# Graph layers: four y staging buffers and four turned-h buffers in rotation, and a reordering of root and bias accumulation in PSUM

A Trainium2 kernel in raw Bass, reviewed for correctness before it was run.

## The reference

~~~python
import numpy as np
import jax
import jax.numpy as jnp
def _softmax(x, axis=-1):
    return jax.nn.softmax(x, axis=axis)
def _gelu(x):
    return jax.nn.gelu(x, approximate=True)
def _silu(x):
    return jax.nn.silu(x)
def _sigmoid(x):
    return jax.nn.sigmoid(x)
def _layernorm(x, axis=-1, eps=1e-05):
    m = jnp.mean(x, axis=axis, keepdims=True)
    v = jnp.var(x, axis=axis, keepdims=True)
    return (x - m) / jnp.sqrt(v + eps)
def _scatter_add(tgt, idx, src, axis=0):
    return tgt.at[idx].add(src)
def _segment_sum(src, seg, n):
    return jax.ops.segment_sum(src, seg, n)
kernel_name = 'mk_gnn_resnorm_d2_gnn_r32_40d893'
def setup_inputs(seed: int=0):
    np.random.seed(seed)
    _w = jnp.asarray
    def _rec_inputs():
        import jax
        import jax.numpy as jnp
        _gk = jax.random.key(seed)
        x = -0.0003713 + 1 * jax.random.normal(jax.random.fold_in(_gk, 1), (3125, 128), jnp.float32)
        src = jax.random.randint(jax.random.fold_in(_gk, 2), (100000,), 0, 3125, jnp.int32)
        dst = jnp.minimum((3125 * jax.random.uniform(jax.random.fold_in(_gk, 3), (100000,)) ** 2.0).astype(jnp.int32), 99999)
        _o = jnp.argsort(dst, stable=True)
        src = src[_o]
        dst = dst[_o]
        edge_attr_64 = -5.16925e-05 + 1.00005 * jax.random.normal(jax.random.fold_in(_gk, 11), (100000, 64), jnp.float32)
        edge_type_8 = jax.random.randint(jax.random.fold_in(_gk, 13), (100000,), 0, 8, jnp.int32)
        return (x, src, dst, edge_attr_64, edge_type_8)
    x, src, dst, edge_attr_64, edge_type_8 = _rec_inputs()
    def _L0_gnn_setup():
        import jax, jax.numpy as jnp
        import numpy as np
        N_NODES = 3125
        N_EDGES = 50000
        IN_CH = 128
        OUT_CH = 128
        EDGE_DIM = 64
        key = jax.random.key(seed)
        ks = jax.random.split(key, 7)
        x = jax.random.normal(ks[0], (N_NODES, IN_CH), dtype=jnp.float32)
        edge_index = jax.random.randint(ks[1], (2, N_EDGES), 0, N_NODES, dtype=jnp.int64)
        edge_attr = jax.random.normal(ks[2], (N_EDGES, EDGE_DIM), dtype=jnp.float32)
        lim1 = 1.0 / np.sqrt(IN_CH)
        W_lin = jax.random.uniform(ks[3], (IN_CH, OUT_CH), minval=-lim1, maxval=lim1, dtype=jnp.float32)
        b_lin = jax.random.uniform(ks[4], (OUT_CH,), minval=-lim1, maxval=lim1, dtype=jnp.float32)
        lim2 = 1.0 / np.sqrt(EDGE_DIM)
        W_edge = jax.random.uniform(ks[5], (EDGE_DIM, OUT_CH), minval=-lim2, maxval=lim2, dtype=jnp.float32)
        b_edge = jax.random.uniform(ks[6], (OUT_CH,), minval=-lim2, maxval=lim2, dtype=jnp.float32)
        return {'x': x, 'edge_index': edge_index, 'edge_attr': edge_attr, 'W_lin': W_lin, 'b_lin': b_lin, 'W_edge': W_edge, 'b_edge': b_edge}
    _L0_gnn_all = _L0_gnn_setup()
    _L0_gnn_in = {k: v for k, v in _L0_gnn_all.items() if k in ('W_lin', 'b_lin', 'W_edge', 'b_edge')}
    del _L0_gnn_all
    def _L1_gnn_setup():
        import jax, jax.numpy as jnp
        import numpy as np
        N = 3125
        E = 18750
        R = 8
        F = 128
        H = 128
        def rgcn_conv(x, src, dst, etype, W, root, bias):
            n, r = (x.shape[0], W.shape[0])
            msg = x[src]
            seg = dst * r + etype
            sums = jax.ops.segment_sum(msg, seg, num_segments=n * r)
            cnt = jax.ops.segment_sum(jnp.ones((src.shape[0],), dtype=x.dtype), seg, num_segments=n * r)
            h = (sums / jnp.maximum(cnt, 1.0)[:, None]).reshape(n, r, -1)
            return jnp.einsum('nrf,rfo->no', h, W) + x @ root + bias
        key = jax.random.key(seed)
        ks = jax.random.split(key, 12)
        s = 0.05
        x = jax.random.normal(ks[0], (N, F), dtype=jnp.float32)
        edge_index = jax.random.randint(ks[1], (2, E), 0, N, dtype=jnp.int64)
        edge_type = jnp.sort(jax.random.randint(ks[2], (E,), 0, R, dtype=jnp.int64))
        return {'x': x, 'edge_index': edge_index, 'edge_type': edge_type, 'W1': jax.random.normal(ks[3], (R, F, H), dtype=jnp.float32) * s, 'root1': jax.random.normal(ks[4], (F, H), dtype=jnp.float32) * s, 'b1': jax.random.normal(ks[5], (H,), dtype=jnp.float32) * s, 'W2': jax.random.normal(ks[6], (R, H, H), dtype=jnp.float32) * s, 'root2': jax.random.normal(ks[7], (H, H), dtype=jnp.float32) * s, 'b2': jax.random.normal(ks[8], (H,), dtype=jnp.float32) * s, 'W3': jax.random.normal(ks[9], (R, H, H), dtype=jnp.float32) * s, 'root3': jax.random.normal(ks[10], (H, H), dtype=jnp.float32) * s, 'b3': jax.random.normal(ks[11], (H,), dtype=jnp.float32) * s}
    _L1_gnn_all = _L1_gnn_setup()
    _L1_gnn_in = {k: v for k, v in _L1_gnn_all.items() if k in ('W1', 'root1', 'b1', 'W2', 'root2', 'b2', 'W3', 'root3', 'b3')}
    del _L1_gnn_all
    return {'x': x, 'src': src, 'dst': dst, 'edge_attr_64': edge_attr_64, 'edge_type_8': edge_type_8, 'L0_gnn_W_lin': _L0_gnn_in['W_lin'], 'L0_gnn_b_lin': _L0_gnn_in['b_lin'], 'L0_gnn_W_edge': _L0_gnn_in['W_edge'], 'L0_gnn_b_edge': _L0_gnn_in['b_edge'], 'L1_gnn_W1': _L1_gnn_in['W1'], 'L1_gnn_root1': _L1_gnn_in['root1'], 'L1_gnn_b1': _L1_gnn_in['b1'], 'L1_gnn_W2': _L1_gnn_in['W2'], 'L1_gnn_root2': _L1_gnn_in['root2'], 'L1_gnn_b2': _L1_gnn_in['b2'], 'L1_gnn_W3': _L1_gnn_in['W3'], 'L1_gnn_root3': _L1_gnn_in['root3'], 'L1_gnn_b3': _L1_gnn_in['b3']}
def reference(x, src, dst, edge_attr_64, edge_type_8, L0_gnn_W_lin, L0_gnn_b_lin, L0_gnn_W_edge, L0_gnn_b_edge, L1_gnn_W1, L1_gnn_root1, L1_gnn_b1, L1_gnn_W2, L1_gnn_root2, L1_gnn_b2, L1_gnn_W3, L1_gnn_root3, L1_gnn_b3):
    import jax
    import jax.numpy as jnp
    def _L0_gnn_ref(x, edge_index, edge_attr, W_lin, b_lin, W_edge, b_edge):
        import jax, jax.numpy as jnp
        import numpy as np
        N_NODES = 3125
        N_EDGES = 50000
        IN_CH = 128
        OUT_CH = 128
        EDGE_DIM = 64
        h = x @ W_lin + b_lin
        row, col = (edge_index[0], edge_index[1])
        x_j = h[col]
        msg = x_j + (edge_attr @ W_edge + b_edge)
        aggr = jax.ops.segment_sum(msg, row, num_segments=h.shape[0])
        return jax.nn.relu(aggr)
    def _L1_gnn_ref(x, edge_index, edge_type, W1, root1, b1, W2, root2, b2, W3, root3, b3):
        import jax, jax.numpy as jnp
        import numpy as np
        N = 3125
        E = 18750
        R = 8
        F = 128
        H = 128
        def rgcn_conv(x, src, dst, etype, W, root, bias):
            n, r = (x.shape[0], W.shape[0])
            msg = x[src]
            seg = dst * r + etype
            sums = jax.ops.segment_sum(msg, seg, num_segments=n * r)
            cnt = jax.ops.segment_sum(jnp.ones((src.shape[0],), dtype=x.dtype), seg, num_segments=n * r)
            h = (sums / jnp.maximum(cnt, 1.0)[:, None]).reshape(n, r, -1)
            return jnp.einsum('nrf,rfo->no', h, W) + x @ root + bias
        src, dst = (edge_index[0], edge_index[1])
        u = jax.nn.relu(rgcn_conv(x, src, dst, edge_type, W1, root1, b1))
        u = jax.nn.relu(rgcn_conv(u, src, dst, edge_type, W2, root2, b2))
        return rgcn_conv(u, src, dst, edge_type, W3, root3, b3)
    edge_index = jnp.stack([src, dst])
    x = _layernorm(x + _L0_gnn_ref(x, edge_index, edge_attr_64, L0_gnn_W_lin, L0_gnn_b_lin, L0_gnn_W_edge, L0_gnn_b_edge), axis=-1)
    x = _layernorm(x + _L1_gnn_ref(x, edge_index, edge_type_8, L1_gnn_W1, L1_gnn_root1, L1_gnn_b1, L1_gnn_W2, L1_gnn_root2, L1_gnn_b2, L1_gnn_W3, L1_gnn_root3, L1_gnn_b3), axis=-1)
    return x
_drawn_inputs = setup_inputs
def setup_inputs(seed=0):
    import zlib
    import numpy as np
    out = dict(_drawn_inputs(seed))
    spreads = {}
    factors = {}
    for name, (base, spread) in spreads.items():
        noise = np.random.default_rng([zlib.crc32(name.encode()), seed]).standard_normal(out[name].shape)
        drawn = base * np.exp(spread * noise) if base else spread * noise
        out[name] = jnp.asarray(drawn.astype(out[name].dtype))
    for name, factor in factors.items():
        out[name] = (out[name] * factor).astype(out[name].dtype)
    return out
~~~

## The kernel before

This version passed the check below.

Parts that the change does not touch are left out, as marked.

~~~python
from contextlib import ExitStack
import concourse.bass as bass
from concourse import mybir
F32 = mybir.dt.float32
F16 = mybir.dt.float16
I32 = mybir.dt.int32
ALU = mybir.AluOpType
ACT = mybir.ActivationFunctionType
AX = mybir.AxisListType
ET = mybir.EngineType
P = 128
D = 128
EA = 64
R = 8
EPS = 1e-5
CH = 8
CLAMPED = "a count of window starts at or before the tile, less one, cannot leave 0..NW-1"
def ds(start, size):
    return bass.ds(start, size)
def gnn_resnorm(nc, x, src, dst, edge_attr, edge_type, W_lin, b_lin, W_edge, b_edge, W1, root1, b1,
                W2, root2, b2, W3, root3, b3, out):
    N = x.shape[0]
    E = src.shape[0]
    NW = -(-N // P)
    LAST = N - (NW - 1) * P
    COLS = -(-E // (P * CH * 2)) * CH * 2
    FULL = E - (P - 1) * COLS
    EC = COLS // CH
    TC = -(-(E // P + NW) // CH)
    TILES = TC * CH
    HT = TILES // 2
    HC = COLS // 2
    SLOTS = TILES * P
    EA1 = EA + 1
    SUM = D + EA1
    META = 3
    ZB = 8
    SPARE = TILES - (E + P - 1) // P
    PAY = EA + META
    FREE = 4095
    FREE_WIN = FREE >> 7
    CB = 11
    NB = 4
    LEAD = 14
    PACE = COLS * NB // (EC - LEAD) // NB * NB
# ... lines 46 to 50 left out
    with ctx:
        def sb(name, shape, dt=F32):
            return ctx.enter_context(nc.sbuf_tensor(name, shape, dt))
        def sem(name):
            return ctx.enter_context(nc.semaphore(name))
        slot_rows = nc.dram_tensor("slot_rows", [SLOTS + NW * P + COLS, PAY], F32).ap()
        slot_blocks = slot_rows.rearrange("(b r) f -> b (r f)", r=P // ZB)
        y_table = [nc.dram_tensor(f"y_table{l}", [NW * P * R, D], F32).ap() for l in range(3)]
# ... lines 59 to 110 left out
        slot_lo = sb("slot_lo", [P, TILES])
        slot_type = sb("slot_type", [P, TILES])
        slot_w = sb("slot_w", [P, TILES])
        inv_cnt = sb("inv_cnt", [P, NW * R])
        sel_t = sb("sel_t", [P, CH * R])
        sel_tw = sb("sel_tw", [P, CH * R])
        w_sum = sb("w_sum", [P, CH])
        last_slots = sb("last_slots", [P, CH * (D + PAY)])
        idx_st = sb("idx_st", [P, NB, CH], I32)
        stats = sb("stats", [P, NW * 6])
        mv = sb("mv", [P, NW * 2])
        rstd = sb("rstd", [P, NW])
        late_a = in_win[:, :].bitcast(F32)
        late_b = count_to[:, :].bitcast(F32)
        sel_f = late_a[:, 0:2048].rearrange("p (b k m) -> p b k m", b=2, k=CH)
        sel_sT = late_a[:, 2048:3072].rearrange("p (b m) -> p b m", b=2)
        sel_s = late_a[:, 3072:4096].bitcast(F16).rearrange("p (b k m) -> p b k m", b=2, k=CH)
        CS = CH * (D + PAY)
        slots = [late_a[:, 4096 + b * CS:4096 + (b + 1) * CS] for b in range(NB - 1)] + [last_slots[:, :]]
        slots = [s.rearrange("p (k f) -> p k f", k=CH) for s in slots]
        rows = late_a[:, 4096:6144].rearrange("p (b k f) -> p b k f", b=2, k=CH)
        h = late_a[:, 6144:6144 + NW * D]
        sort_h = late_a[:, 4096:4096 + NB * (4 * P + TILES + NW * R) // 2].bitcast(F16)
        cuts = [0]
        for width in (P, 2 * P, TILES, P, NW * R):
            cuts.append(cuts[-1] + NB * width)
        sel_lo, sel_lo_hi, sel_hi, sel_dst, sel_wt = (
            sort_h[:, a:z].rearrange("p (b m) -> p b m", b=NB) for a, z in zip(cuts, cuts[1:]))
        assert 4096 + (NB - 1) * CS <= 9344 and 4096 + cuts[-1] // 2 <= 9344
        sums = late_b[:, 0:NW * SUM]
        kept_hT = late_b[:, 0:NW * P]
        y_st = late_b[:, NW * D:NW * D + 2 * R * D].rearrange("p (b f) -> p b f", b=2)
        hT = late_b[:, NW * D + 2 * R * D:NW * D + 2 * R * D + 4 * P].rearrange("p (b f) -> p b f", b=2)
        nodes = late_b[:, 5760:5760 + NW * D]
        assert NW * D + 2 * R * D + 4 * P == 5760 and 5760 + NW * D <= NW * COLS // 2
        win_st = late_a[:, 9344:9344 + 2 * SUM].rearrange("p (b f) -> p b f", b=2)
        assert 6144 + NW * D == 9344 and 9344 + 2 * SUM <= NW * COLS // 2
        assert 2 * CH * P == 2048
        w_lin = sb("w_lin", [P, D])
        w_ea = sb("w_ea", [EA1, D])
        b_two = sb("b_two", [EA1, 2, D])
        WR = (R + 1) * D
        w_rel = [meta[:, 0:WR], meta[:, WR:2 * WR],
                 raw[:, :, :].rearrange("p a c -> p (a c)").bitcast(F32)[:, 0:WR]]
        bias = [sb(f"bias{l}", [1, D]) for l in range(3)]
        ps = ctx.enter_context(nc.psum_tensor("ps", [P, 8, 512], F32))
        ps_flat = ps[:, :, :].rearrange("p a b -> p (a b)")
        ACC = -(-NW * D // 512)
        DVE_BANKS = ACC // 2 + 1
        TRN = [ps[:, 4 + half, 0:256].bitcast(F16) for half in range(2)]
        LOOK = ps[:, 6, 0:CH * R]
        assert ACC == 7 and 2 * SUM <= 512 and CH == 8
        names = ("tails_set iota_made zeros_made pool_const src_in dst_in type_in x_in w_in spare_cleared to_clear_made last_cleared "
                 "dve_step mask_made scan_made behind_made half_made rows_made counts_ready offsets_ready term_made term_added "
                 "start_turned started_made windows_made meta_made staged lo_picked codes_made "
                 "hi_picked sort_used slots_made slots_used idx_made sel_made picks_made turned "
                 "turned_copied pair_made tile_added looked looked_used w_step weighted "
                 "bias_made nodes_cleared chunk_begun n_staged h_staged n_turned n_copied n_made n_taken n_stat bn_step sd_made h_made h_made_act h_turned "
                 "h_copied hT_kept root_staged root_added y_made y_taken_act y_taken_dve l_idx_made l_sel_made l_chunk_used "
                 "summed out_made out_in")
        S = {n: sem(n) for n in names.split()}
        ea_in_sem = [sem(f"ea_loaded{i}") for i in range(2)]
        scattered = [sem(f"scattered{i}") for i in range(NB)]
        slots_in = [sem(f"slots_in{i}") for i in range(NB)]
        gathered = [sem(f"gathered{i}") for i in range(NB)]
        l_gathered = [sem(f"l_gathered{i}") for i in range(2)]
        y_written = [sem(f"y_written{i}") for i in range(2)]
        NCONST = 8
        block = ctx.enter_context(nc.Block())
        def wait_used(eng, semaphore, value):
            if not (isinstance(value, int) and value == 0):
                eng.wait_ge(semaphore, value)
        def in_turns(eng, n, body, turns=2):
            for i in range(turns):
                body(i, i, 0)
            with eng.Fori(1, n // turns) as j:
                for b in range(turns):
                    body(turns * j + b, b, j)
            for i in range(n // turns * turns, n):
                body(i, i % turns, i // turns)
        def in_turns_ahead(eng, n, early, late, turns=2):
            early(0, 0, 0)
            for i in range(turns):
# ... lines 194 to 201 left out
        def _(sp):
# ... lines 203 to 210 left out
            edges(2, edge_type, S["type_in"])
            attr_by_col = bass.AP(tensor=edge_attr.tensor, offset=edge_attr.offset,
                                  ap=[[COLS * EA, P], [1, COLS * EA]])
            def load_attr(i, par, parts):
# ... lines 215 to 236 left out
            def load_weights():
                sp.dma_start(w_lin[:, :], W_lin).then_inc(S["w_in"], 16)
                sp.dma_start(w_ea[0:EA, :], W_edge).then_inc(S["w_in"], 16)
                for i, b in enumerate((b_lin, b_edge)):
                    sp.dma_start(b_two[EA:EA1, i, :], b.rearrange("(a f) -> a f", a=1)).then_inc(S["w_in"], 16)
                for l, (W, root, b) in enumerate(((W1, root1, b1), (W2, root2, b2), (W3, root3, b3))):
                    sp.dma_start(w_rel[l][:, 0:R * D].rearrange("f (r o) -> f r o", r=R),
                                 W.rearrange("r f o -> f r o")).then_inc(S["w_in"], 16)
                    sp.dma_start(w_rel[l][:, R * D:(R + 1) * D], root).then_inc(S["w_in"], 16)
                    sp.dma_start(bias[l][:, :], b.rearrange("(a f) -> a f", a=1)).then_inc(S["w_in"], 16)
            load_x()
            for b in range(NB):
                sp.wait_ge(scattered[b], 16 * CH * -(-(EC - b) // NB))
            sp.wait_ge(S["sort_used"], COLS + NB)
            def load_slots(i, b, n):
                sp.wait_ge(S["slots_used"], i + 1)
                sp.dma_start(slots[b][:, :, D:D + PAY],
                             slot_chunks[ds(i, 1), :, :, :].squeeze(0)
                             ).then_inc(slots_in[b], 16)
                if isinstance(i, int) and i == NB - 1:
                    load_weights()
            in_turns(sp, TC, load_slots, NB)
            for l in range(3):
                def store_y(w, par, n):
                    sp.wait_ge(S["y_taken_act"], w + (l * NW + 3))
                    sp.wait_ge(S["y_taken_dve"], w + (l * NW + 3))
                    sp.dma_start(y_rows[l][ds(w * P, P), :], y_st[:, par, :]).then_inc(y_written[par], 16)
                in_turns(sp, NW, store_y)
            sp.wait_ge(S["out_made"], 1)
            sp.dma_start(out[0:(NW - 1) * P, :].rearrange("(w p) f -> p w f", p=P),
                         h[:, 0:(NW - 1) * D].rearrange("p (w f) -> p w f", f=D)).then_inc(S["out_in"], 16)
            sp.dma_start(out[(NW - 1) * P:N, :], h[0:LAST, (NW - 1) * D:NW * D]).then_inc(S["out_in"], 16)
            sp.wait_ge(S["out_in"], 32)
        @block.gpsimd
        def _(pool):
            nc.gpsimd.memset(raw[:, :, FULL:COLS], FREE).then_inc(S["tails_set"], 1)
            nc.gpsimd.iota(iota[:, :], pattern=[[1, TILES]], base=0, channel_multiplier=0,
                           allow_small_or_imprecise_dtypes=True).then_inc(S["iota_made"], 1)
            nc.gpsimd.memset(zeros[:, :], 0.0).then_inc(S["zeros_made"], 1)
            nc.gpsimd.memset(ones[:, :], 1.0).then_inc(S["pool_const"], 1)
            nc.gpsimd.memset(meta[:, :], 1.0).then_inc(S["pool_const"], 1)
            nc.gpsimd.iota(iota_h[:, :], pattern=[[1, TILES]], base=0, channel_multiplier=0,
                           allow_small_or_imprecise_dtypes=True).then_inc(S["pool_const"], 1)
            nc.gpsimd.iota(iota1[:, :], pattern=[[1, P]], base=1, channel_multiplier=0,
                           allow_small_or_imprecise_dtypes=True).then_inc(S["pool_const"], 1)
            pool.wait_ge(S["pool_const"], 4)
            nc.gpsimd.affine_select(out=ident[:, :], in_=ones[:, :], compare_op=ALU.is_equal, fill=0.0, base=0,
                                    pattern=[[1, P]], channel_multiplier=-1).then_inc(S["pool_const"], 1)
            nc.gpsimd.affine_select(out=ident_h[:, :], in_=ones[:, :], compare_op=ALU.is_equal, fill=0.0,
                                    base=0, pattern=[[1, P]], channel_multiplier=-1
                                    ).then_inc(S["pool_const"], 1)
            nc.gpsimd.affine_select(out=before[:, :], in_=ones[:, :], compare_op=ALU.is_gt, fill=0.0, base=0,
                                    pattern=[[1, P]], channel_multiplier=-1).then_inc(S["pool_const"], 1)
            nc.gpsimd.memset(eps[:, :], EPS).then_inc(S["pool_const"], 1)
            pool.wait_ge(S["zeros_made"], 1)
            pool.wait_ge(S["spare_cleared"], 16)
            pool.wait_ge(S["to_clear_made"], 1)
            for k in range(ZB):
                nc.gpsimd.indirect_dma_start(
                    out=slot_blocks, out_offset=bass.IndirectOffsetOnAxis(ap=clear_idx[0:NW, k:k + 1], axis=0),
                    in_=zeros[0:NW, :], in_offset=None).then_inc(S["last_cleared"], 16)
            pool.wait_ge(S["last_cleared"], 16 * ZB)
            def scatter(i, b, n):
                pool.wait_ge(S["staged"], 3 * i + 9)
                pool.sem_inc(S["chunk_begun"], 1)
                for k in range(CH):
                    nc.gpsimd.indirect_dma_start(
                        out=slot_rows, out_offset=bass.IndirectOffsetOnAxis(ap=row_st[:, b, k:k + 1], axis=0),
                        in_=stage[:, b, PAY * k:PAY * (k + 1)], in_offset=None).then_inc(scattered[b], 16)
            in_turns(pool, EC, scatter, NB)
            def gather_x(i, b, n):
                pool.wait_ge(S["idx_made"], i + 1)
                pool.sem_inc(S["chunk_begun"], 1)
                for k in range(CH):
                    nc.gpsimd.indirect_dma_start(
                        out=slots[b][:, k, 0:D], out_offset=None, in_=x,
                        in_offset=bass.IndirectOffsetOnAxis(ap=idx_st[:, b, k:k + 1], axis=0)
                        ).then_inc(gathered[b], 16)
            in_turns(pool, TC, gather_x, NB)
            pool.wait_ge(S["tile_added"], TILES + CH)
            def stage_sums(w, par, n):
                pool.wait_ge(S["n_turned"], w + 1)
                nc.gpsimd.tensor_copy(win_st[:, par, :], sums[:, ds(w * SUM, SUM)]
                                      ).then_inc(S["n_staged"], 1)
            in_turns(pool, NW, stage_sums)
            for l in range(3):
                if l:
                    pool.wait_ge(S["h_made"], NW + DVE_BANKS * l)
                    pool.wait_ge(S["h_made_act"], (ACC - DVE_BANKS) * l)
                def stage_h(w, par, n):
                    if l == 0:
                        pool.wait_ge(S["h_made"], w + 1)
                    pool.wait_ge(S["h_turned"], w + (l * NW + 1))
                    nc.gpsimd.tensor_copy(win_st[:, par, 0:D], (h if l else nodes)[:, ds(w * D, D)]
                                          ).then_inc(S["h_staged"], 1)
                in_turns(pool, NW, stage_h)
                pool.wait_ge(y_written[0], 16 * (NW // 2 + 1) * (l + 1))
                pool.wait_ge(y_written[1], 16 * (NW // 2) * (l + 1))
                def gather_y(i, par, n):
                    pool.wait_ge(S["l_idx_made"], i + (l * TC + 1))
                    pool.wait_ge(S["l_chunk_used"], i + (l * TC + 1))
                    pool.sem_inc(S["chunk_begun"], 1)
                    for k in range(CH):
                        nc.gpsimd.indirect_dma_start(
                            out=rows[:, par, k, :], out_offset=None, in_=y_table[l],
                            in_offset=bass.IndirectOffsetOnAxis(ap=idx_st[:, par, k:k + 1], axis=0)).then_inc(l_gathered[par], 16)
                in_turns(pool, TC, gather_y)
        @block.scalar
        def _(act):
            act.sem_inc(S["staged"], 6)
            act.sem_inc(S["y_taken_act"], 2)
            def copy(o, i, func=ACT.Copy, **kw):
                return nc.scalar.activation(o, i, func, **kw)
            def build_rows(i, par, loaded, b, n):
                act.wait_ge(ea_in_sem[par], 32 * loaded + 32)
                wait_used(act, scattered[b], 16 * CH * n)
                st = stage[:, b, :].rearrange("p (k f) -> p k f", f=PAY)
                copy(st[:, :, 0:EA], ea_in[:, par, :].rearrange("p (k f) -> p k f", f=EA)
                     ).then_inc(S["staged"], 1)
                if isinstance(i, int) and i == 0:
                    act.wait_ge(S["meta_made"], 1)
                copy(st[:, :, EA:PAY], meta[:, ds(i * CH * META, CH * META)].rearrange("p (k f) -> p k f", f=META)
                     ).then_inc(S["staged"], 1)
                if isinstance(i, int) and i == 0:
                    act.wait_ge(S["rows_made"], 1)
                copy(row_st[:, b, :], row_of[:, ds(i * CH, CH)]).then_inc(S["staged"], 1)
            def weigh_codes(c, b):
                act.wait_ge(S["lo_picked"], c + 1)
                for q, code in enumerate((code_hi, code_lo)):
                    ins = copy(sel_lo_hi[:, b, q * P:(q + 1) * P], sel_lo[:, b, :], scale=code[:, ds(c, 1)])
                ins.then_inc(S["codes_made"], 1)
            act.wait_ge(S["pool_const"], NCONST)
            copy(half_h[:, :], ident[:, :], scale=0.5).then_inc(S["half_made"], 1)
            for i in range(LEAD):
                build_rows(i, i % 2, i // 2, i % NB, i // NB)
# ... lines 372 to 380 left out
            def make_idx(i, b, n):
                act.wait_ge(slots_in[b], 16 * n + 16)
                copy(idx_st[:, b, :], slots[b][:, :, D + EA + 2]).then_inc(S["idx_made"], 1)
            def copy_turned(i, b, n):
                for half in range(2):
                    act.wait_ge(S["turned"], 2 * i + half + 1)
                    act.wait_ge(S["looked"], 2 * i + half + 1)
                    copy(sel_sT[:, half, :], TRN[half]).then_inc(S["turned_copied"], 1)
            in_turns_ahead(act, TC, make_idx, copy_turned, NB)
            def copy_turned_sums(w, par, n):
                act.wait_ge(S["n_turned"], w + 3)
                act.wait_ge(S["n_made"], w + 1)
                copy(hT[:, par, 0:P], ps[:, par, 0:P])
                copy(hT[0:EA1, par, P:2 * P], ps[0:EA1, par, P:2 * P]).then_inc(S["n_copied"], 1)
            in_turns(act, NW, copy_turned_sums)
            def root_of_var(k):
                act.wait_ge(S["bn_step"], NW * (k + 1))
                nc.scalar.activation(rstd[:, :], mv[:, :].rearrange("p (w t) -> p w t", t=2)[:, :, 1],
                                     ACT.Sqrt, bias=eps[:, 0:1]).then_inc(S["sd_made"], 1)
            root_of_var(0)
            for l in range(3):
                def copy_hT(w, par, n):
                    act.wait_ge(S["h_turned"], w + (l * NW + 3))
                    act.wait_ge(S["y_made"], w + (l * NW + 1))
                    copy(hT[:, par, 0:P], ps[:, par, 0:P], ACT.Relu if l else ACT.Copy
                         ).then_inc(S["h_copied"], 1)
                    act.wait_ge(S["h_copied"], w + (l * NW + 1))
                    copy(kept_hT[:, ds(w * P, P)], hT[:, par, 0:P]).then_inc(S["hT_kept"], 1)
                def take_y(w, par, n):
                    act.wait_ge(S["y_made"], w + (l * NW + 3))
                    wait_used(act, y_written[par], 16 * n + 16 * l * (NW // 2 + 1 - par))
                    copy(y_st[:, par, 0:512], ps[:, 2 + 2 * par, :]).then_inc(S["y_taken_act"], 1)
                in_turns_ahead(act, NW, copy_hT, take_y)
                act.wait_ge(S["hT_kept"], NW * (l + 1))
                def stage_hT(w, par, n):
                    act.wait_ge(S["root_added"], w + (l * NW + 1))
                    copy(hT[:, par, 0:P], kept_hT[:, ds(w * P, P)]).then_inc(S["root_staged"], 1)
                def edge_idx(i, par, n):
                    wait_used(act, l_gathered[par], 16 * CH * n + 16 * CH * l * (TC // 2 + 1 - par))
                    copy(idx_st[:, par, :], slot_row[:, ds(i * CH, CH)]).then_inc(S["l_idx_made"], 1)
                for i in range(2):
                    edge_idx(i, i, 0)
                in_turns(act, NW, stage_hT)
                with act.Fori(1, TC // 2) as j:
                    for par in range(2):
                        edge_idx(2 * j + par, par, j)
                edge_idx(TC - 1, 0, TC // 2)
                if l < 2:
                    act.wait_ge(S["l_chunk_used"], TC * (l + 1) + 2)
                    for b in range(DVE_BANKS, ACC):
                        n = min(512, NW * D - 512 * b)
                        copy(h[:, 512 * b:512 * b + n], ps[:, b, 0:n]).then_inc(S["h_made_act"], 1)
            root_of_var(1)
        @block.tensor
        def _(pe):
            pe.sem_inc(S["slots_used"], NB)
            pe.sem_inc(S["sort_used"], NB)
            for name in ("term_added", "looked", "n_made", "l_chunk_used", "y_made",
                         "n_turned", "h_turned", "root_added"):
                pe.sem_inc(S[name], 2)
            def clear(banks):
                for b in banks:
                    nc.tensor.matmul(ps[:, b, :], zeros[:, 0:P], zeros[:, 0:512],
                                     start=True, stop=False, skip_group_check=True)
            def add(o, a, b):
                return nc.tensor.matmul(o, a, b, start=False, stop=False, skip_group_check=True)
            def whole(o, a, b):
                return nc.tensor.matmul(o, a, b, start=True, stop=True, skip_group_check=True)
            def windows(k, i):
                _, w = nc.values_load_multi_w_load_instructions(
                    tile_win[0:1, k, ds(i * CH, CH)], engines=[ET.PE], min_val=0, max_val=NW - 1,
                    skip_runtime_bounds_check_because=CLAMPED)
                return w
            pe.wait_ge(S["pool_const"], NCONST)
            pe.wait_ge(S["zeros_made"], 1)
            pe.wait_ge(S["half_made"], 1)
            zeros_h = zeros[:, 0:P // 2].bitcast(F16)
            for k in range(2):
                pe.wait_ge(S["counts_ready"], k + 1)
                whole(ps[:, 5, 0:NW], before[:, :], counts[:, :])
                whole(ps[:, 5, 256:256 + NW], ones[:, :], counts[:, :]).then_inc(S["offsets_ready"], 1)
                for q in range(2):
                    if k == 0:
                        pe.wait_ge(S["behind_made"], 1)
                        nc.tensor.matmul(ps[:, 6 + q, 0:HC], ident[:, :], behind[:, q * HC:(q + 1) * HC],
                                         start=True, stop=False, skip_group_check=True)
                    else:
                        nc.tensor.matmul(ps[:, 6 + q, 0:HC], zeros_h, in_win[:, q * HC:(q + 1) * HC],
                                         start=True, stop=False, skip_group_check=True)
                def add_terms(w, par, n):
                    pe.wait_ge(S["term_made"], w + (k * NW + 1))
# ... lines 472 to 485 left out
            def sort_column(c, b, n):
                pe.wait_ge(S["codes_made"], c + 1)
                pe.wait_ge(S["hi_picked"], c + 1)
                for q in range(2):
                    for s in range(2):
                        add(ps[:, 2 * q + s, 0:HT], sel_lo_hi[:, b, q * P:(q + 1) * P],
                            sel_hi[:, b, s * HT:(s + 1) * HT])
                add(ps[:, 4, 0:NW * R], sel_dst[:, b, :], sel_wt[:, b, :]).then_inc(S["sort_used"], 1)
            in_turns(pe, COLS, sort_column, NB)
            pe.wait_ge(S["slots_made"], 1)
            def general(i, b, n):
                w_dst = windows(1, i)
                pe.wait_ge(S["picks_made"], i + 1)
                for half in range(2):
                    wait_used(pe, S["turned_copied"], 2 * i + half)
                    for k in range(4):
                        t = nc.tensor.transpose(TRN[half][:, P * k:P * (k + 1)],
                                                sel_s[:, b % 2, 4 * half + k, :], ident_h[:, :])
                    t.then_inc(S["turned"], 1)
                pe.wait_ge(S["sel_made"], i + 1)
                pe.wait_ge(gathered[b], 16 * CH * n + 16 * CH)
                for k in range(CH):
                    if k % 2 == 0:
                        pe.wait_ge(S["tile_added"], i * CH + k + 2)
                    m = whole(ps[:, k // 2, SUM * (k % 2):SUM * (k % 2 + 1)], sel_f[:, b % 2, k, :],
                              slots[b][:, k, 0:SUM])
                    if k % 2:
                        m.then_inc(S["pair_made"], 1)
                wait_used(pe, S["looked_used"], i)
                for half in range(2):
                    pe.wait_ge(S["turned_copied"], 2 * i + half + 1)
                    for k in range(4 * half, 4 * half + 4):
                        m = whole(LOOK[:, R * k:R * (k + 1)], sel_sT[:, half, P * (k % 4):P * (k % 4 + 1)],
                                  inv_cnt[:, ds(w_dst[k] * R, R)])
                    m.then_inc(S["looked"], 1)
                pe.wait_ge(S["pair_made"], i * (CH // 2) + CH // 2)
                pe.sem_inc(S["slots_used"], 1)
            in_turns(pe, TC, general, NB)
            pe.wait_ge(S["bias_made"], 1)
            pe.wait_ge(S["w_in"], 16 * 13)
            def turn_sums(w, par, n):
                pe.wait_ge(S["n_staged"], w + 1)
                nc.tensor.transpose(ps[:, par, 0:P], win_st[:, par, 0:D], ident[:, :])
                nc.tensor.transpose(ps[0:EA1, par, P:2 * P], win_st[:, par, D:SUM], ident[:, :]
                                    ).then_inc(S["n_turned"], 1)
            def node_sums(w, par, n):
                pe.wait_ge(S["n_copied"], w + 1)
                pe.wait_ge(S["n_taken"], w + 1)
                nc.tensor.matmul(ps[:, 2 + par, 0:D], hT[:, par, 0:P], w_lin[:, :], start=True, stop=False)
                nc.tensor.matmul(ps[:, 2 + par, 0:D], hT[0:EA1, par, P:2 * P], w_ea[:, :], start=False,
                                 stop=True).then_inc(S["n_made"], 1)
            in_turns_ahead(pe, NW, turn_sums, node_sums)
            for l in range(3):
                def turn_h(w, par, n):
                    pe.wait_ge(S["h_staged"], w + (l * NW + 1))
                    nc.tensor.transpose(ps[:, par, 0:P], win_st[:, par, 0:D], ident[:, :]
                                        ).then_inc(S["h_turned"], 1)
                def make_y(w, par, n):
                    pe.wait_ge(S["h_copied"], w + (l * NW + 1))
                    pe.wait_ge(S["y_taken_act"], w + (l * NW + 1))
                    pe.wait_ge(S["y_taken_dve"], w + (l * NW + 1))
                    for q in range(2):
                        m = whole(ps[:, 2 + 2 * par + q, :], hT[:, par, 0:P], w_rel[l][:, 512 * q:512 * (q + 1)])
                    m.then_inc(S["y_made"], 1)
                in_turns_ahead(pe, NW, turn_h, make_y)
                pe.wait_ge(S["y_taken_act"], NW * (l + 1) + 2)
                pe.wait_ge(S["y_taken_dve"], NW * (l + 1) + 2)
                for b in range(ACC):
                    n = min(512, NW * D - 512 * b)
                    nc.tensor.matmul(ps[:, b, 0:n], ones[0:1, :],
                                     bias[l][:, :].unsqueeze(1).to_broadcast([1, n // D, D]),
                                     start=True, stop=False, skip_group_check=True)
                def add_root(w, par, n):
                    pe.wait_ge(S["root_staged"], w + (l * NW + 1))
                    add(ps_flat[:, ds(w * D, D)], hT[:, par, 0:P], w_rel[l][:, R * D:(R + 1) * D]
                        ).then_inc(S["root_added"], 1)
                in_turns(pe, NW, add_root)
                def relational(i, par, n):
                    w = windows(1, i)
                    pe.wait_ge(S["l_sel_made"], i + (l * TC + 1))
                    pe.wait_ge(l_gathered[par], 16 * CH * n + 16 * CH * (l * (TC // 2 + 1 - par) + 1))
                    for k in range(CH):
                        m = add(ps_flat[:, ds(w[k] * D, D)], sel_f[:, par, k, :], rows[:, par, k, :])
                    m.then_inc(S["l_chunk_used"], 1)
                in_turns(pe, TC, relational)
        @block.vector
        def _(dve):
            dve.sem_inc(S["tile_added"], CH)
            dve.sem_inc(S["n_taken"], 2)
            dve.sem_inc(S["y_taken_dve"], 2)
            v = nc.vector
            steps = [0]
            def then(ins):
                ins.then_inc(S["dve_step"], 1)
                steps[0] += 1
                dve.wait_ge(S["dve_step"], steps[0])
            def bits(o, i, a, op, b=None, op2=None):
                then(v.tensor_scalar(o, i, a, b, op, op2) if op2 is not None else
                     v.tensor_scalar(o, i, a, None, op))
            def clear_last_tiles():
                then(v.tensor_scalar(empty[:, :], tiles_f[:, :], 0.0, None, ALU.is_equal))
                then(v.scalar_tensor_tensor(last_tile[:, :], iota[:, 0:NW], float(TILES + 1), cum[:, :],
                                            ALU.add, ALU.subtract))
                then(v.tensor_tensor(empty[:, :], empty[:, :], last_tile[:, :], ALU.mult))
                then(v.scalar_tensor_tensor(last_tile[:, :], cum[:, :], -1.0, empty[:, :], ALU.add, ALU.add))
                then(v.scalar_tensor_tensor(last_tile[:, :], last_tile[:, :], float(ZB), ident[:, 0:NW],
                                            ALU.mult, ALU.mult))
                then(v.tensor_reduce(to_clear[:, :], last_tile[:, :], AX.X, ALU.add))
                v.tensor_scalar(clear_idx[:, :], iota[:, 0:ZB], to_clear[:, 0:1], None, ALU.add
                                ).then_inc(S["to_clear_made"], 1)
            def rank(k, index, slot, between=None):
# ... lines 597 to 650 left out
            def rest_of_rows():
                then(v.tensor_scalar(behind[:, :], raw[:, 0, :], float(FREE), 0.5, ALU.is_equal, ALU.mult))
                v.scalar_tensor_tensor(behind[:, :], iota[:, 0:COLS], float(SLOTS + NW * P + 1), behind[:, :],
                                       ALU.add, ALU.mult).then_inc(S["behind_made"], 1)
                dve.wait_ge(S["pool_const"], NCONST)
                meta_v = meta[:, :].rearrange("p (c f) -> p c f", f=META)
# ... lines 657 to 722 left out
            def take_chunk(i, b, n):
# ... lines 724 to 745 left out
                v.tensor_tensor(slot_w[:, ds(i * CH, CH)], w_sum[:, :], slot_used[:, ds(i * CH, CH)], ALU.mult
                                ).then_inc(S["weighted"], 1)
            in_turns_ahead(dve, TC, one_hots, take_chunk, NB)
            dve.wait_ge(S["w_in"], 16 * 13)
            v.tensor_tensor(w_ea[EA:EA1, :], b_two[EA:EA1, 0, :], b_two[EA:EA1, 1, :], ALU.add
                            ).then_inc(S["bias_made"], 1)
            dve.wait_ge(S["x_in"], 32)
            def add_node_sums(w, par, n):
                dve.wait_ge(S["n_made"], w + 3)
                at = nodes[:, ds(w * D, D)]
                v.scalar_tensor_tensor(at, ps[:, 2 + par, 0:D], 0.0, at, ALU.max, ALU.add
                                       ).then_inc(S["n_taken"], 1)
                dve.wait_ge(S["n_taken"], w + 3)
                v.bn_stats(stats[:, ds(w * 6, 6)], at).then_inc(S["n_stat"], 1)
            in_turns(dve, NW, add_node_sums)
            def norm(t, k, done):
                dve.wait_ge(S["n_stat"], NW * (k + 1))
# ... lines 763 to 766 left out
                then(v.reciprocal(rstd[:, :], rstd[:, :]))
                for w in range(NW):
                    at = t[:, w * D:(w + 1) * D]
                    m = v.tensor_scalar(at, at, mv[:, 2 * w:2 * w + 1], rstd[:, w:w + 1], ALU.subtract, ALU.mult)
                    if done is not None:
                        m.then_inc(done, 1)
                return m
            norm(nodes, 0, S["h_made"])
            for l in range(3):
                def take_y(w, par, n):
                    dve.wait_ge(S["y_made"], w + (l * NW + 3))
                    wait_used(dve, y_written[par], 16 * n + 16 * l * (NW // 2 + 1 - par))
                    v.tensor_copy(y_st[:, par, 512:1024], ps[:, 3 + 2 * par, :]).then_inc(S["y_taken_dve"], 1)
                in_turns(dve, NW, take_y)
                def weighted_one_hots(i, par, n):
                    dve.wait_ge(S["l_chunk_used"], i + (l * TC + 1))
                    for k in range(CH):
                        m = v.tensor_scalar(sel_f[:, par, k, :], iota[:, 0:P], slot_lo[:, ds(i * CH + k, 1)],
                                            slot_w[:, ds(i * CH + k, 1)], ALU.is_equal, ALU.mult)
                    m.then_inc(S["l_sel_made"], 1)
                in_turns(dve, TC, weighted_one_hots)
                dve.wait_ge(S["l_chunk_used"], TC * (l + 1) + 2)
                if l < 2:
                    for b in range(DVE_BANKS):
                        v.tensor_copy(h[:, 512 * b:512 * (b + 1)], ps[:, b, :]).then_inc(S["h_made"], 1)
            made = NW + 2 * DVE_BANKS
            for b in range(ACC):
                n = min(512, NW * D - 512 * b)
                at = ds(512 * b, n)
                v.tensor_tensor(h[:, at], ps[:, b, 0:n], nodes[:, at], ALU.add).then_inc(S["h_made"], 1)
            for w in range(NW):
                if w * D % 512 == 0:
# ... lines 799 to 801 left out
_INS = ["x", "src", "dst", "edge_attr_64", "edge_type_8", "L0_gnn_W_lin", "L0_gnn_b_lin", "L0_gnn_W_edge",
        "L0_gnn_b_edge", "L1_gnn_W1", "L1_gnn_root1", "L1_gnn_b1", "L1_gnn_W2", "L1_gnn_root2", "L1_gnn_b2",
        "L1_gnn_W3", "L1_gnn_root3", "L1_gnn_b3"]
def kernel(**inputs):
# ... lines 806 to 808 left out
    from concourse.bass_utils import run_bass_kernel_spmd as _run
    nc = _bacc.Bacc("TRN2", target_bir_lowering=False, num_devices=1)
    arrays, args = {}, []
    for name in _INS:
        a = _np.ascontiguousarray(inputs[name])
        arrays[f"in_{name}_dram"] = a
        args.append(nc.dram_tensor(f"in_{name}_dram", a.shape, _mybir.dt.from_np(a.dtype), kind="ExternalInput").ap())
    shape = inputs["x"].shape
    args.append(nc.dram_tensor("out_dram", shape, _mybir.dt.float32, kind="ExternalOutput").ap())
# ... lines 818 to 821 left out
~~~

## The change

The change deepens the pipelines of the three relational layers. The y rows leave through four SBUF staging buffers with one DMA semaphore each, and the turned node features for the root product rotate through four `hT` slots. The root products now open the accumulators directly with `start=True`. The bias products move behind the first two relational chunks, so the tensor engine can start on root work sooner and add the bias while gathers are in flight.

~~~diff
--- before.py
+++ after.py
@@ -116,8 +116,9 @@
         sel_tw = sb("sel_tw", [P, CH * R])
         w_sum = sb("w_sum", [P, CH])
         last_slots = sb("last_slots", [P, CH * (D + PAY)])
         idx_st = sb("idx_st", [P, NB, CH], I32)
+        more_y = sb("more_y", [P, R * D])
         stats = sb("stats", [P, NW * 6])
         mv = sb("mv", [P, NW * 2])
         rstd = sb("rstd", [P, NW])
         late_a = in_win[:, :].bitcast(F32)
@@ -138,12 +139,13 @@
             sort_h[:, a:z].rearrange("p (b m) -> p b m", b=NB) for a, z in zip(cuts, cuts[1:]))
         assert 4096 + (NB - 1) * CS <= 9344 and 4096 + cuts[-1] // 2 <= 9344
         sums = late_b[:, 0:NW * SUM]
         kept_hT = late_b[:, 0:NW * P]
-        y_st = late_b[:, NW * D:NW * D + 2 * R * D].rearrange("p (b f) -> p b f", b=2)
-        hT = late_b[:, NW * D + 2 * R * D:NW * D + 2 * R * D + 4 * P].rearrange("p (b f) -> p b f", b=2)
+        y_st = [late_b[:, NW * D:NW * D + R * D], late_b[:, NW * D + R * D:NW * D + 2 * R * D],
+                last_slots[:, 0:R * D], more_y[:, :]]
+        hT = late_b[:, NW * D + 2 * R * D:NW * D + 2 * R * D + NB * P].rearrange("p (b m) -> p b m", b=NB)
         nodes = late_b[:, 5760:5760 + NW * D]
-        assert NW * D + 2 * R * D + 4 * P == 5760 and 5760 + NW * D <= NW * COLS // 2
+        assert NW * D + 2 * R * D + NB * P == 5760 and len(y_st) == NB and NW % NB == 1 and 5760 + NW * D <= NW * COLS // 2
         win_st = late_a[:, 9344:9344 + 2 * SUM].rearrange("p (b f) -> p b f", b=2)
         assert 6144 + NW * D == 9344 and 9344 + 2 * SUM <= NW * COLS // 2
         assert 2 * CH * P == 2048
         w_lin = sb("w_lin", [P, D])
@@ -173,11 +175,13 @@
         scattered = [sem(f"scattered{i}") for i in range(NB)]
         slots_in = [sem(f"slots_in{i}") for i in range(NB)]
         gathered = [sem(f"gathered{i}") for i in range(NB)]
         l_gathered = [sem(f"l_gathered{i}") for i in range(2)]
-        y_written = [sem(f"y_written{i}") for i in range(2)]
+        y_written = [sem(f"y_written{i}") for i in range(NB)]
         NCONST = 8
         block = ctx.enter_context(nc.Block())
+        def y_written_before(l, b):
+            return 16 * l * -(-(NW - b) // NB)
         def wait_used(eng, semaphore, value):
             if not (isinstance(value, int) and value == 0):
                 eng.wait_ge(semaphore, value)
         def in_turns(eng, n, body, turns=2):
@@ -256,13 +260,13 @@
                 if isinstance(i, int) and i == NB - 1:
                     load_weights()
             in_turns(sp, TC, load_slots, NB)
             for l in range(3):
-                def store_y(w, par, n):
+                def store_y(w, b, n):
                     sp.wait_ge(S["y_taken_act"], w + (l * NW + 3))
                     sp.wait_ge(S["y_taken_dve"], w + (l * NW + 3))
-                    sp.dma_start(y_rows[l][ds(w * P, P), :], y_st[:, par, :]).then_inc(y_written[par], 16)
-                in_turns(sp, NW, store_y)
+                    sp.dma_start(y_rows[l][ds(w * P, P), :], y_st[b]).then_inc(y_written[b], 16)
+                in_turns(sp, NW, store_y, NB)
             sp.wait_ge(S["out_made"], 1)
             sp.dma_start(out[0:(NW - 1) * P, :].rearrange("(w p) f -> p w f", p=P),
                          h[:, 0:(NW - 1) * D].rearrange("p (w f) -> p w f", f=D)).then_inc(S["out_in"], 16)
             sp.dma_start(out[(NW - 1) * P:N, :], h[0:LAST, (NW - 1) * D:NW * D]).then_inc(S["out_in"], 16)
@@ -329,10 +333,10 @@
                     pool.wait_ge(S["h_turned"], w + (l * NW + 1))
                     nc.gpsimd.tensor_copy(win_st[:, par, 0:D], (h if l else nodes)[:, ds(w * D, D)]
                                           ).then_inc(S["h_staged"], 1)
                 in_turns(pool, NW, stage_h)
-                pool.wait_ge(y_written[0], 16 * (NW // 2 + 1) * (l + 1))
-                pool.wait_ge(y_written[1], 16 * (NW // 2) * (l + 1))
+                for b in range(NB):
+                    pool.wait_ge(y_written[b], y_written_before(l + 1, b))
                 def gather_y(i, par, n):
                     pool.wait_ge(S["l_idx_made"], i + (l * TC + 1))
                     pool.wait_ge(S["l_chunk_used"], i + (l * TC + 1))
                     pool.sem_inc(S["chunk_begun"], 1)
@@ -389,39 +393,40 @@
             in_turns_ahead(act, TC, make_idx, copy_turned, NB)
             def copy_turned_sums(w, par, n):
                 act.wait_ge(S["n_turned"], w + 3)
                 act.wait_ge(S["n_made"], w + 1)
-                copy(hT[:, par, 0:P], ps[:, par, 0:P])
-                copy(hT[0:EA1, par, P:2 * P], ps[0:EA1, par, P:2 * P]).then_inc(S["n_copied"], 1)
+                copy(hT[:, par, :], ps[:, par, 0:P])
+                copy(hT[0:EA1, 2 + par, :], ps[0:EA1, par, P:2 * P]).then_inc(S["n_copied"], 1)
             in_turns(act, NW, copy_turned_sums)
             def root_of_var(k):
                 act.wait_ge(S["bn_step"], NW * (k + 1))
                 nc.scalar.activation(rstd[:, :], mv[:, :].rearrange("p (w t) -> p w t", t=2)[:, :, 1],
                                      ACT.Sqrt, bias=eps[:, 0:1]).then_inc(S["sd_made"], 1)
             root_of_var(0)
             for l in range(3):
-                def copy_hT(w, par, n):
+                def copy_hT(w, b, n):
+                    par = b % 2
                     act.wait_ge(S["h_turned"], w + (l * NW + 3))
                     act.wait_ge(S["y_made"], w + (l * NW + 1))
-                    copy(hT[:, par, 0:P], ps[:, par, 0:P], ACT.Relu if l else ACT.Copy
+                    copy(hT[:, par, :], ps[:, par, 0:P], ACT.Relu if l else ACT.Copy
                          ).then_inc(S["h_copied"], 1)
                     act.wait_ge(S["h_copied"], w + (l * NW + 1))
-                    copy(kept_hT[:, ds(w * P, P)], hT[:, par, 0:P]).then_inc(S["hT_kept"], 1)
-                def take_y(w, par, n):
+                    copy(kept_hT[:, ds(w * P, P)], hT[:, par, :]).then_inc(S["hT_kept"], 1)
+                def take_y(w, b, n):
                     act.wait_ge(S["y_made"], w + (l * NW + 3))
-                    wait_used(act, y_written[par], 16 * n + 16 * l * (NW // 2 + 1 - par))
-                    copy(y_st[:, par, 0:512], ps[:, 2 + 2 * par, :]).then_inc(S["y_taken_act"], 1)
-                in_turns_ahead(act, NW, copy_hT, take_y)
+                    wait_used(act, y_written[b], 16 * n + y_written_before(l, b))
+                    copy(y_st[b][:, 0:512], ps[:, 2 + 2 * (b % 2), :]).then_inc(S["y_taken_act"], 1)
+                in_turns_ahead(act, NW, copy_hT, take_y, NB)
                 act.wait_ge(S["hT_kept"], NW * (l + 1))
-                def stage_hT(w, par, n):
+                def stage_hT(w, b, n):
                     act.wait_ge(S["root_added"], w + (l * NW + 1))
-                    copy(hT[:, par, 0:P], kept_hT[:, ds(w * P, P)]).then_inc(S["root_staged"], 1)
+                    copy(hT[:, b, :], kept_hT[:, ds(w * P, P)]).then_inc(S["root_staged"], 1)
                 def edge_idx(i, par, n):
                     wait_used(act, l_gathered[par], 16 * CH * n + 16 * CH * l * (TC // 2 + 1 - par))
                     copy(idx_st[:, par, :], slot_row[:, ds(i * CH, CH)]).then_inc(S["l_idx_made"], 1)
                 for i in range(2):
                     edge_idx(i, i, 0)
-                in_turns(act, NW, stage_hT)
+                in_turns(act, NW, stage_hT, NB)
                 with act.Fori(1, TC // 2) as j:
                     for par in range(2):
                         edge_idx(2 * j + par, par, j)
                 edge_idx(TC - 1, 0, TC // 2)
@@ -435,10 +440,11 @@
         def _(pe):
             pe.sem_inc(S["slots_used"], NB)
             pe.sem_inc(S["sort_used"], NB)
             for name in ("term_added", "looked", "n_made", "l_chunk_used", "y_made",
-                         "n_turned", "h_turned", "root_added"):
+                         "n_turned", "h_turned"):
                 pe.sem_inc(S[name], 2)
+            pe.sem_inc(S["root_added"], NB)
             def clear(banks):
                 for b in banks:
                     nc.tensor.matmul(ps[:, b, :], zeros[:, 0:P], zeros[:, 0:512],
                                      start=True, stop=False, skip_group_check=True)
@@ -530,10 +536,10 @@
                                     ).then_inc(S["n_turned"], 1)
             def node_sums(w, par, n):
                 pe.wait_ge(S["n_copied"], w + 1)
                 pe.wait_ge(S["n_taken"], w + 1)
-                nc.tensor.matmul(ps[:, 2 + par, 0:D], hT[:, par, 0:P], w_lin[:, :], start=True, stop=False)
-                nc.tensor.matmul(ps[:, 2 + par, 0:D], hT[0:EA1, par, P:2 * P], w_ea[:, :], start=False,
+                nc.tensor.matmul(ps[:, 2 + par, 0:D], hT[:, par, :], w_lin[:, :], start=True, stop=False)
+                nc.tensor.matmul(ps[:, 2 + par, 0:D], hT[0:EA1, 2 + par, :], w_ea[:, :], start=False,
                                  stop=True).then_inc(S["n_made"], 1)
             in_turns_ahead(pe, NW, turn_sums, node_sums)
             for l in range(3):
                 def turn_h(w, par, n):
@@ -544,30 +550,29 @@
                     pe.wait_ge(S["h_copied"], w + (l * NW + 1))
                     pe.wait_ge(S["y_taken_act"], w + (l * NW + 1))
                     pe.wait_ge(S["y_taken_dve"], w + (l * NW + 1))
                     for q in range(2):
-                        m = whole(ps[:, 2 + 2 * par + q, :], hT[:, par, 0:P], w_rel[l][:, 512 * q:512 * (q + 1)])
+                        m = whole(ps[:, 2 + 2 * par + q, :], hT[:, par, :], w_rel[l][:, 512 * q:512 * (q + 1)])
                     m.then_inc(S["y_made"], 1)
                 in_turns_ahead(pe, NW, turn_h, make_y)
                 pe.wait_ge(S["y_taken_act"], NW * (l + 1) + 2)
                 pe.wait_ge(S["y_taken_dve"], NW * (l + 1) + 2)
-                for b in range(ACC):
-                    n = min(512, NW * D - 512 * b)
-                    nc.tensor.matmul(ps[:, b, 0:n], ones[0:1, :],
-                                     bias[l][:, :].unsqueeze(1).to_broadcast([1, n // D, D]),
-                                     start=True, stop=False, skip_group_check=True)
-                def add_root(w, par, n):
+                def add_root(w, b, n):
                     pe.wait_ge(S["root_staged"], w + (l * NW + 1))
-                    add(ps_flat[:, ds(w * D, D)], hT[:, par, 0:P], w_rel[l][:, R * D:(R + 1) * D]
-                        ).then_inc(S["root_added"], 1)
-                in_turns(pe, NW, add_root)
+                    nc.tensor.matmul(ps_flat[:, ds(w * D, D)], hT[:, b, :], w_rel[l][:, R * D:(R + 1) * D],
+                                     start=True, stop=False, skip_group_check=True).then_inc(S["root_added"], 1)
+                in_turns(pe, NW, add_root, NB)
                 def relational(i, par, n):
                     w = windows(1, i)
                     pe.wait_ge(S["l_sel_made"], i + (l * TC + 1))
                     pe.wait_ge(l_gathered[par], 16 * CH * n + 16 * CH * (l * (TC // 2 + 1 - par) + 1))
                     for k in range(CH):
                         m = add(ps_flat[:, ds(w[k] * D, D)], sel_f[:, par, k, :], rows[:, par, k, :])
                     m.then_inc(S["l_chunk_used"], 1)
+                    if isinstance(i, int) and i < 2:
+                        for b in range(i * DVE_BANKS, ACC if i else DVE_BANKS):
+                            n = min(512, NW * D - 512 * b)
+                            add(ps[:, b, 0:n], ones[0:1, :], bias[l][:, :].unsqueeze(1).to_broadcast([1, n // D, D]))
                 in_turns(pe, TC, relational)
         @block.vector
         def _(dve):
             dve.sem_inc(S["tile_added"], CH)
@@ -772,13 +777,13 @@
                         m.then_inc(done, 1)
                 return m
             norm(nodes, 0, S["h_made"])
             for l in range(3):
-                def take_y(w, par, n):
+                def take_y(w, b, n):
                     dve.wait_ge(S["y_made"], w + (l * NW + 3))
-                    wait_used(dve, y_written[par], 16 * n + 16 * l * (NW // 2 + 1 - par))
-                    v.tensor_copy(y_st[:, par, 512:1024], ps[:, 3 + 2 * par, :]).then_inc(S["y_taken_dve"], 1)
-                in_turns(dve, NW, take_y)
+                    wait_used(dve, y_written[b], 16 * n + y_written_before(l, b))
+                    v.tensor_copy(y_st[b][:, 512:1024], ps[:, 3 + 2 * (b % 2), :]).then_inc(S["y_taken_dve"], 1)
+                in_turns(dve, NW, take_y, NB)
                 def weighted_one_hots(i, par, n):
                     dve.wait_ge(S["l_chunk_used"], i + (l * TC + 1))
                     for k in range(CH):
                         m = v.tensor_scalar(sel_f[:, par, k, :], iota[:, 0:P], slot_lo[:, ds(i * CH + k, 1)],
~~~

## The check

The check is the build for the chip, then a run in the instruction-level simulator with its race detector on. The run must end, and the outputs must be finite and agree with the reference within bounds. The ways it can end:

A. it passes
B. a data race: two accesses to the same memory (SBUF, PSUM or DRAM) that nothing orders, a PSUM bank conflict among them
C. a semaphore race: a wait that different increments can meet, or an increment or clear that is not ordered with a wait and can change what the wait sees
D. deadlock or hang: instructions wait on each other for ever, whether the build finds the cycle, the simulator stops, or the run times out
E. NaN or inf turns up in an output or on the way
F. wrong values: finite, but they differ from the reference by more than the check allows
G. a read of memory that was never written or still holds another tile's data, or an access out of bounds
H. the build refuses the kernel: no space, an operand or instruction that the hardware rules do not allow, or a check of the builder such as low-precision accumulation
I. the chip stops the program with an error

## The review, before the run

Sizes: NW = 25, NB = 4, TC = 101, ACC = 7, DVE_BANKS = 4. Each PSUM bank holds four 128-column windows; bank 6 holds only window 24.

**PSUM accumulators (least trusted).** Before, one bias matmul per bank with `start=True` covered all the columns in use. Every root and relational product then used `add` (`start=False`). Now `add_root` writes `ps_flat[:, ds(w * D, D)]` with `start=True, stop=False, skip_group_check=True` once per window, so four times per full bank.

The Trainium skill's page "PSUM — Partial Sum Buffer" says a first-matmul flag clears the written-bits of the whole 2 KiB bank over the quadrants written. The data stay, and a later matmul without the flag overwrites wherever the bit is clear.

Trace bank 0:
- Windows 0, 1 and 2 are written. Then `add_root(3)` clears the bank's bits and sets only columns 384–511.
- The root data of windows 0–2 remain, but with clear bits.
- In `relational(0)`, the first `add` into a window with clear bits replaces its root term.
- The bias `add(ps[:, b, 0:n], ...)` then overwrites any column still clear and adds elsewhere.
- Windows 0–2 therefore end as relational sum plus bias, without `h @ root`. Window 3 is right.

The same happens in banks 1–5, so 18 of 25 windows lose their root term in every layer. Window 24 is alone in bank 6 and survives. With root entries at scale 0.05 and 128 unit-variance inputs, the lost term is about 0.57 per element in layer 1, and later layers inherit the error. All values stay finite. `skip_group_check=True` silences the check on groups sharing a bank.

**Bias placement otherwise.** Chunk 0 covers banks 0–3 and chunk 1 covers banks 4–6; both are Python ints in the `in_turns` prologue. These products follow that chunk's `l_chunk_used` increment, but the readers wait for `TC * (l + 1) + 2`, which lies behind them in PE order. Safe.

**Bank reuse.** Before `add_root`, PE waits for `y_taken_act` and `y_taken_dve` at `NW * (l + 1) + 2`, so banks 2–5 have been read. The last `make_y` waits on `h_copied`, so banks 0–1 are free. Safe.

**y staging.**
- Stores per layer by slot are 7, 6, 6, 6, which `-(-(NW - b) // NB)` gives. `take_y` waits `16 * n + y_written_before(l, b)` on both engines.
- `store_y` waits for both halves, so at most one DMA per semaphore is in flight. Pool waits for the full totals before gathering.
- `b % 2` equals `w % 2`, so the PSUM banks match `make_y`.

**Reused memory.** `last_slots` holds 8 × 195 = 1560 floats and 1024 are used. Its readers on PE, ACT and DVE finish before `y_made`: PE waits for `bias_made`, which follows DVE's `take_chunk`. `sums` overlaps `y_st[0]` and `y_st[1]` as before, and is read out before the layers.

**hT.** 3200 + 2048 + 512 = 5760, as asserted. `root_added` starts at 4 and `stage_hT(w)` waits `w + l * NW + 1`, so w = 4 waits for the first root product. Across layers, ACT has already waited for every relational chunk. Slots 2 and 3 previously held edge sums, which PE finished reading before any `y_made`. The last `take_y` waits for all 25 `y_made`, so `hT[0]` and `hT[1]` are free before `stage_hT`.

**Loops.** 25 % 4 = 1 and 101 % 4 = 1, so the remainder handling in `in_turns_ahead` is the shape already used with NB turns. No wait exceeds its supply.

**Space.** `more_y` adds 4 KiB per partition. The two large windows take about 39 KiB each, and the remaining visible tiles appear to leave room; some declarations are not shown.

Chances: A 8%, B 4%, C 2%, D 2%, E 1%, F 78%, G 2%, H 3%, I 0%.
Forecast: F

## The result

The version gave wrong values.

~~~text
output 0 (3125, 128): relative error 4.177e-01 (under 2e-2 is asked for); farthest at (2189, 36): 0.08487851172685623 for -2.5101318359375
~~~

## The repair

A later version passed the same check. Against the failing version:

~~~diff
--- before.py
+++ after.py
@@ -138,19 +138,19 @@
         sel_lo, sel_lo_hi, sel_hi, sel_dst, sel_wt = (
             sort_h[:, a:z].rearrange("p (b m) -> p b m", b=NB) for a, z in zip(cuts, cuts[1:]))
         assert 4096 + (NB - 1) * CS <= 9344 and 4096 + cuts[-1] // 2 <= 9344
         sums = late_b[:, 0:NW * SUM]
         kept_hT = late_b[:, 0:NW * P]
         y_st = [late_b[:, NW * D:NW * D + R * D], late_b[:, NW * D + R * D:NW * D + 2 * R * D],
                 last_slots[:, 0:R * D], more_y[:, :]]
         hT = late_b[:, NW * D + 2 * R * D:NW * D + 2 * R * D + NB * P].rearrange("p (b m) -> p b m", b=NB)
         nodes = late_b[:, 5760:5760 + NW * D]
-        assert NW * D + 2 * R * D + NB * P == 5760 and len(y_st) == NB and NW % NB == 1 and 5760 + NW * D <= NW * COLS // 2
+        assert NB * D == 512 and NW * D + 2 * R * D + NB * P == 5760 and len(y_st) == NB and NW % NB == 1 and 5760 + NW * D <= NW * COLS // 2
         win_st = late_a[:, 9344:9344 + 2 * SUM].rearrange("p (b f) -> p b f", b=2)
         assert 6144 + NW * D == 9344 and 9344 + 2 * SUM <= NW * COLS // 2
         assert 2 * CH * P == 2048
         w_lin = sb("w_lin", [P, D])
         w_ea = sb("w_ea", [EA1, D])
         b_two = sb("b_two", [EA1, 2, D])
         WR = (R + 1) * D
         w_rel = [meta[:, 0:WR], meta[:, WR:2 * WR],
                  raw[:, :, :].rearrange("p a c -> p (a c)").bitcast(F32)[:, 0:WR]]
@@ -553,19 +553,19 @@
                     for q in range(2):
                         m = whole(ps[:, 2 + 2 * par + q, :], hT[:, par, :], w_rel[l][:, 512 * q:512 * (q + 1)])
                     m.then_inc(S["y_made"], 1)
                 in_turns_ahead(pe, NW, turn_h, make_y)
                 pe.wait_ge(S["y_taken_act"], NW * (l + 1) + 2)
                 pe.wait_ge(S["y_taken_dve"], NW * (l + 1) + 2)
                 def add_root(w, b, n):
                     pe.wait_ge(S["root_staged"], w + (l * NW + 1))
                     nc.tensor.matmul(ps_flat[:, ds(w * D, D)], hT[:, b, :], w_rel[l][:, R * D:(R + 1) * D],
-                                     start=True, stop=False, skip_group_check=True).then_inc(S["root_added"], 1)
+                                     start=b == 0, stop=False, skip_group_check=True).then_inc(S["root_added"], 1)
                 in_turns(pe, NW, add_root, NB)
                 def relational(i, par, n):
                     w = windows(1, i)
                     pe.wait_ge(S["l_sel_made"], i + (l * TC + 1))
                     pe.wait_ge(l_gathered[par], 16 * CH * n + 16 * CH * (l * (TC // 2 + 1 - par) + 1))
                     for k in range(CH):
                         m = add(ps_flat[:, ds(w[k] * D, D)], sel_f[:, par, k, :], rows[:, par, k, :])
                     m.then_inc(S["l_chunk_used"], 1)
                     if isinstance(i, int) and i < 2:
~~~

## Which parts matter

Each of these was run through the same check:

- only the part of the repair at lines 147 to 147 (from `assert NW * D + 2 * R * D + NB * P == 5760 and len(y_st) == NB and NW `) of the failing version: gave wrong values, as before
- only the part of the repair at lines 562 to 562 (from `start=True, stop=False, skip_group_check=True).then_inc(S["root_added"`) of the failing version: passed the check

## Why

**The fault.** `add_root` opened an accumulation once per window instead of once per PSUM bank:

`nc.tensor.matmul(ps_flat[:, ds(w * D, D)], hT[:, b, :], w_rel[l][:, R * D:(R + 1) * D], start=True, stop=False, skip_group_check=True)`

A window is D = 128 columns and a bank is 512, so windows 4q to 4q+3 share bank q. The Trainium skill ("PSUM — Partial Sum Buffer") says that a matmul with the first-matmul flag clears the written-bits of the whole bank over the quadrants it writes, and leaves the data. A later matmul without the flag adds where the bit is set and overwrites where it is clear.

**The order of events in one full bank.**
1. The root products of windows 4q to 4q+3 are written in turn, each clearing the bank's bits. Afterwards all four root terms are still in memory, but only the columns of window 4q+3 have their bits set.
2. The next `add` into windows 4q to 4q+2 overwrites the root term. It is either a relational product or the bias product that follows chunk 0 (banks 0 to 3) or chunk 1 (banks 4 to 6). Whichever comes first, it sets the bits and everything after it accumulates.
3. Those three windows end as relational sum plus bias, without the root term.

Banks 0 to 5 lose three windows each, so 18 of the 25 windows are wrong. Window 24 is alone in bank 6 and keeps its root term. The wrong layer outputs feed the next layers through `y_table`, so later layers are wrong elsewhere too.

The reported node fits. Node 2189 is in window 17 (17 × 128 = 2176). That window starts at column 2176, which is 128 columns into bank 4, so it is the second of windows 16 to 19 and its bits are cleared again by windows 18 and 19.

The old version did not meet this. One bias matmul per bank, `start=True` over `ps[:, b, 0:n]`, set the bits of every column in use, and all root and relational products were `add`s.

**The repair.** `start=b == 0` removes the fault. `in_turns(pe, NW, add_root, NB)` passes b as window mod 4, in the unrolled prologue, inside the loop and in the tail. The first window of each bank therefore clears the bank's bits and writes. The other three find their bits clear, overwrite stale data and set their bits. Nothing clears the bank again before the relational and bias `add`s. Window 24 has b = 0, so bank 6 is opened as well.

Run alone, this line passed the check. It cures the fault. `skip_group_check=True` is on the line before and after the repair.

The added `NB * D == 512` in the assert already held (4 × 128) and changes no instruction. Run alone, it still gave wrong values. It only guards the assumption that b = 0 marks the start of a bank.

**Not settled.** The figure 4.177e-01 and the value at (2189, 36) were not derived from the inputs. The printed code also does not show whether a relational or a bias product was the first to overwrite window 17; the final sum is the same.

## On a chip

Yes: the Trainium skill ("PSUM — Partial Sum Buffer") describes this clearing as measured on trn2, and says that one group's first-matmul flag clearing another's bits gives wrong numbers and no error. On the chip the same 18 windows would silently lose their root term; no chip run is shown.

## The review in hindsight

The review was right. The deciding step was to set the width of a window against the width of a bank: "four times per full bank". It then traced the bits of bank 0 through `add_root(3)` and counted 18 of 25 windows losing their root term. The reported node lies in one of those 18. It also noted that the matmul carries `skip_group_check=True`, which it took to silence the check on groups sharing a bank; no run without that argument is shown.

One sentence covers one case of several: "In `relational(0)`, the first `add` into a window with clear bits replaces its root term." A window may receive its first relational product only in a later chunk. Where that product comes after the bank's bias product, the bias product does the overwriting. The next bullet allows for this, and the final sum is the same, so the forecast does not suffer.

"No wait exceeds its supply" is stated without the totals written out. The repaired version, which keeps all the new semaphores and buffers, passed the check.

## What to carry to other kernels

When a change moves the `start=True` from one matmul covering a bank to several narrower ones, count how many of them fall in the same bank. On trn2 the flag clears the written-bits of the whole bank over the quadrants written, so a later matmul into the same bank and quadrants must not carry it while earlier groups there still have products to add. The data survive the clear and are lost at the next add into those columns, so look at what accumulates later. Where the group check is skipped, this count has to be done by hand.
